# A change to a kernel

A Trainium2 kernel in raw Bass. Each change is traced through the code before it is run; then its result is given, and at the end why.

## The inputs

From the reference program:

~~~python
kernel_name = 'mk_flamingo_gated_d1_seqx_r2_a8a510'
~~~

The reference program's inputs, by name, type and shape:

~~~text
x: float32 [2, 2048, 512]
ctx_1024: float32 [2, 154, 512]
g_xattn: float32 [1]
g_ffn: float32 [1]
L0_ffn_gate_w: float32 [8, 512]
L0_ffn_expert_w: float32 [8, 512, 512]
~~~

## The kernel

This version passes the check below. Parts that the changes do not touch are left out, as marked.

~~~python
from contextlib import ExitStack
import concourse.bass as bass
from concourse import mybir
ALU = mybir.AluOpType
ACT = mybir.ActivationFunctionType
F32 = mybir.dt.float32
BF16 = mybir.dt.bfloat16
F16 = mybir.dt.float16
U32 = mybir.dt.uint32
I32 = mybir.dt.int32
AX = mybir.AxisListType
P = 128
BIG = 1e30
EPS = 1e-5
def flamingo_block(nc, x_d, ctx_d, gx_d, gf_d, gate_d, exp_d, out_d):
    B, T, C = x_d.shape
    S = ctx_d.shape[1]
    E = gate_d.shape[0]
    CH = C // P
    NT = B * T // P
    GT = 4
    NG = NT // GT
    GW = GT * P
    GB = NG // B
    ORDER = [b * GB + g for g in (0, GB - 1, 1, GB - 2) for b in range(B)]
    SM = P
# ... lines 27 to 35 stand in the diff
    W1 = W + 1
    TW = W1 + 5
    WORD = TW // 2 - 1
# ... lines 39 to 46 stand in the diff
    NC = -(-NS // CS)
# ... lines 48 to 53 left out
    SR3 = 96
    K = 2
    TB = NT // B
    KT = K * TB
    JT = KT + E - 1
    assert B == 2 and T >= P
    NX = GT
    UX = 4
    UY = 8
    UP = 2
    AHEAD = 11
    SEQ = [(0, j) for j in range(AHEAD)]
# ... lines 66 to 70 left out
    IDS, PARTS = 1, 3
    SETS = IDS + PARTS + 1
    LAST = E + 1
    G = E + 1
    x2_d = [nc.dram_tensor(f"x2_rows{b}", (T, C), F32, kind="Internal").ap() for b in range(B)]
    dist_d = nc.dram_tensor("dist_rows", (ROWS, T), F32, kind="Internal").ap()
    stop_d = nc.dram_tensor("stops", (P, NS), F32, kind="Internal").ap()
    with ExitStack() as ctx:
        def sb(name, shape, dt=F32):
            return ctx.enter_context(nc.sbuf_tensor(name, shape, dt))
        def sem(name):
            return ctx.enter_context(nc.semaphore(name))
        psum = ctx.enter_context(nc.psum_tensor("psum", [P, 8, 512], F32))
        x = sb("tokens", [P, NT, C])
        big = sb("big", [P, CH, B * T])
# ... lines 86 to 94 stand in the diff
        half = NT * C // 2
# ... lines 96 to 122 left out
        turnm, turnr = early[:, 0:HP], early[:, HP:2 * HP]
# ... lines 124 to 127 left out
        (cls, size, per, base, leave, inner, edge, outer, blk, sign, offs, offj, starts, inlane, jv, jcol) = (
            lv[:, k:k + 1] for k in range(16))
        last = sb("last_rows", [P, NB])
        flips = sb("flips", [P, P // 2])
        aab = sb("aab", [P, B])
# ... lines 133 to 136 left out
        cgx = sb("ctx_gate", [P, B, G])
# ... lines 138 to 144 stand in the diff
        side = sb("side", [P, B])
# ... lines 146 to 149 left out
        bigtile = prow[32:32 + PAD, :].bitcast(F32)[:, 0:T]
        ident = sb("ident", [P, P])
# ... lines 152 to 163 stand in the diff
        eps = sb("eps", [P, 1])
        gates = sb("gates", [P, 2])
# ... lines 166 to 179 stand in the diff
        stopr = work[:, 0:2, :].rearrange("p k c -> p (k c)")[:, 0:2 * (P + 160)].rearrange("p (k r) -> p k r", k=2)
        dsq, dst = work[:, 0:2, :], work[:, 2:4, :]
        gwT = sb("gwT", [P, CH, G])
        sc = sb("sc", [P, 4, NT])
        ssq, sd2 = bb, auxs
# ... lines 185 to 191 stand in the diff
            .rearrange("p (t e) -> p t e", e=E) for k in range(2))
        order = rf[:, NT * E + TB * G + 2 * TB * E:NT * E + TB * G + 3 * TB * E].rearrange("p (e t) -> p e t", e=E)
        tops = rf[:, NT * E + TB * G + 3 * TB * E:NT * E + TB * G + 3 * TB * E + 3 * TB].rearrange(
# ... lines 195 to 215 left out
        sl = NT * E + TB * G + 3 * TB * E + 3 * TB
# ... lines 217 to 229 left out
        earlier = sb("earlier", [P, P], BF16)
        onesq = sb("onesq", [P, P], BF16)
# ... lines 232 to 256 left out
        s_x = [sem(f"x_in{g}") for g in range(NG)]
        s_ctx = sem("ctx_in")
        s_ctr = sem("ctx_rest_in")
        s_gates = sem("gates_in")
        s_pad = sem("pads_out")
        s_const = sem("consts")
        s_pc = sem("pool_chain")
        s_vc = sem("dve_chain")
# ... lines 265 to 285 stand in the diff
        s_do = [sem(f"dist_out{i}") for i in range(2)]
# ... lines 287 to 293 left out
        s_code = sem("codes_laid")
# ... lines 295 to 301 left out
        s_w = [sem(f"expert_in{i}") for i in range(2)]
# ... lines 303 to 306 left out
        s_gc = sem("gate_centred")
        s_gt2 = sem("gate_turned")
        s_gwc = sem("gateT_copied")
        s_cg = sem("ctx_gate_summed")
# ... lines 311 to 319 stand in the diff
        s_fill = sem("entries_filled")
# ... lines 321 to 363 left out
        exp_v = exp_d.rearrange("e (k p) c -> e p k c", p=P)
        def seg(b, h):
            return PAD + (2 * b + h) * SEG
        def skewed(b, h, s0, n):
            row = seg(b, h) - (NB - 1) + s0
            at = dist_d[row:row + n, (NB - 1) * W:NB * W]
            return bass.AP(at.tensor, at.offset, [[T - W, NB], [T, n], [1, W]])
        def tile_of(t):
            return x[:, bass.ds(t, 1), :].rearrange("p o c -> p (o c)")
        def column_of(a, t, j):
# ... lines 374 to 381 stand in the diff
        SQUARED = [[], [], [16, 17], [18, 19], [20, 21, 22], [23, 24, 25], [26, 27], [28, 29, 30], [31]]
# ... lines 383 to 386 left out
        def bank(t):
# ... lines 388 to 393 stand in the diff
            for k in range(2 * B + 1):
                sp.dma_start(dist_d[k * SEG:k * SEG + PAD, :], bigtile[:, :]).then_inc(s_pad, 16)
            def distances_out(u):
                b, h, g = UNITS[u]
                at = (GB - 1 - g if h else g) * GW
                sp.wait_ge(s_dd, u + 1)
# ... lines 400 to 406 stand in the diff
                    sp.wait_ge(s_row, (k - DR + 1) * CS)
                for h in range(2):
                    for b in range(B):
# ... lines 410 to 428 stand in the diff
                sp.dma_start(x[:, GT * g:GT * g + GT, :], x_v[g]).then_inc(s_x[g], 16)
            sp.wait_ge(s_stop, 2)
            sp.dma_start(stop_d[:, :], stops[:, :]).then_inc(s_so, 16)
            sp.wait_ge(s_so, 16)
            for h in range(2):
                for b in range(B):
                    q = (2 * h + b) * NB
                    at = stop_d[q:q + 1, 0 if h else NB - 1:NS]
# ... lines 437 to 454 left out
            for g in range(GB, NG):
                sp.wait_ge(s_x1, GT * (g + 1))
                sp.dma_start(out_v[g], x[:, GT * g:GT * g + GT, :]).then_inc(s_out[g], 16)
        @block.gpsimd
# ... lines 459 to 464 stand in the diff
            nc.gpsimd.memset(zeros[:, :], 0.0).then_inc(s_const, 1)
            nc.gpsimd.memset(onesq[:, :], 1.0).then_inc(s_pc, 1)
            nc.gpsimd.iota(lanei[:, 0:1], [[0, 1]], base=0, channel_multiplier=1).then_inc(s_const, 1)
# ... lines 468 to 484 left out
            for b in range(B):
                cols = flips[:, b * NB:(b + 1) * NB]
                nc.gpsimd.affine_select(out=cols, in_=cols, compare_op=ALU.not_equal, fill=1.0,
                                        base=1 - P // 2 - (b + 1) * NB, pattern=[[1, NB]],
                                        channel_multiplier=1).then_inc(s_const, 1)
            for q in range(2 * B):
                if q:
                    pool.wait_ge(s_pc, 6 + q)
                nc.gpsimd.affine_select(out=last[:, :], in_=last[:, :], compare_op=ALU.not_equal, fill=1.0,
                                        base=1 - (q + 1) * NB, pattern=[[1, NB]], channel_multiplier=1).then_inc(
# ... lines 495 to 509 stand in the diff
                           allow_small_or_imprecise_dtypes=True).then_inc(s_late, 1)
# ... lines 511 to 522 stand in the diff
                n += 1
                pool.wait_ge(s_ctxv, n)
                for p0, p1 in (((0, SR3),), ((32, 64), (64, SR3)), ((64, SR3),))[k]:
                    nc.gpsimd.tensor_copy(srs[p0:p1, :, 0:C], ar[p0:p1, :, :]).then_inc(s_ctxv, 1)
                    n += 1
                    pool.wait_ge(s_ctxv, n)
                if k < 2:
# ... lines 530 to 532 left out
                    nc.gpsimd.tensor_tensor(ar[p0:SR3, :, :], ar[p0:SR3, :, :], srs[p0:SR3, :, 0:C],
                                            ALU.subtract).then_inc(s_ctxv, 1)
                    n += 2
                    pool.wait_ge(s_ctxv, n)
# ... lines 537 to 542 stand in the diff
            nc.gpsimd.tensor_copy(itab[:, :, TW - 1], along(base)).then_inc(s_tabk, 1)
# ... lines 544 to 548 left out
            pool.wait_ge(s_cgc, 3)
            nc.gpsimd.iota(tilen[:, :, :], [[1, JT], [0, KT]], base=0, channel_multiplier=0,
                           allow_small_or_imprecise_dtypes=True).then_inc(s_late, 1)
            nc.gpsimd.iota(keep[:, :], [[0, E], [1, KT]], base=0, channel_multiplier=0,
# ... lines 553 to 559 stand in the diff
                n += 1
                pool.wait_ge(s_cgp, n)
                for p0, p1 in (((0, SR3),), ((32, 64), (64, SR3)), ((64, SR3),))[k]:
                    nc.gpsimd.tensor_copy(srs[p0:p1, :, C:C + G], cgr[p0:p1, :, :]).then_inc(s_cgp, 1)
# ... lines 564 to 621 left out
        def _(v):
            chain = [0]
            def link(ins):
                chain[0] += 1
                ins.then_inc(s_vc, 1)
# ... lines 627 to 633 stand in the diff
            for k in range(3):
# ... lines 635 to 646 left out
                link(v.memset(outer[q * NB:q * NB + 1, :], BIG))
# ... lines 648 to 691 stand in the diff
# ... lines 692 to 709 left out
# ... lines 710 to 717 stand in the diff
# ... lines 718 to 747 left out
            def spread(ap, dims):
                return bass.AP(ap.tensor, ap.offset, [ap.ap[0]] + dims)
# ... lines 750 to 808 left out
            link(v.tensor_scalar(y, owns, per, CODE, ALU.mult, ALU.subtract))
            v.tensor_scalar(ok, y, 0.0, None, ALU.is_gt)
            link(v.tensor_scalar(z, y, sign, offs, ALU.mult, ALU.add))
# ... lines 812 to 820 stand in the diff
            v.tensor_copy(stopr[hl, 1, H - 1:H], jcol[hl, :])
            v.tensor_copy(stopr[hi, 1, H + 1:S], stopr[hi, 0, H:S - 1])
            link(v.tensor_copy(stopr[hi, 1, H:H + 1], jcol[hi, :]))
            for k in range(2):
                ins = v.tensor_copy(stopr[:, k, 160:160 + SR3].rearrange("p (j r) -> p j r", j=3)[:, :, 0:SR],
# ... lines 826 to 834 left out
            def cells(b, half, between=lambda: None):
# ... lines 836 to 844 left out
# ... lines 845 to 851 stand in the diff
            def lnk(ins):
                ln[0] += 1
                ins.then_inc(s_gt, 1)
# ... lines 855 to 861 left out
            def scales(b):
                ts = slice(b * TB, (b + 1) * TB)
                v.wait_ge(s_sd2, b + 1)
                lnk(v.reciprocal(rs2[:, ts], sd2[:, ts]))
                v.tensor_tensor(sc[:, 0, ts], sc[:, 0, ts], rs2[:, ts], ALU.mult).then_inc(s_dif, 1)
# ... lines 867 to 873 stand in the diff
                lnk(v.tensor_tensor(logit[:, :, :], ug[:, :, 0:E], xgs[:, ts, :], ALU.add))
                v.scalar_tensor_tensor(nm2[:, ts], ug[:, :, E], -1.0, mv[:, ts, 0], ALU.mult,
                                       ALU.subtract).then_inc(s_m2, 1)
# ... lines 877 to 1023 left out
# ... lines 1024 to 1030 stand in the diff
                              ctx_d[:, SM:S, :].rearrange("b p c -> p b c")).then_inc(s_ctr, 16)
            act.dma_start(gates[:, 0:1], bass.AP(gx_d.tensor, gx_d.offset, [[0, P], [1, 1]])).then_inc(s_gates, 16)
            act.dma_start(gates[:, 1:2], bass.AP(gf_d.tensor, gf_d.offset, [[0, P], [1, 1]])).then_inc(s_gates, 16)
            def roots(i):
                g = ORDER[i]
                act.wait_ge(s_stat, GT * (i + 1))
                if i == 0:
                    act.wait_ge(s_eps, 1)
                nc.scalar.activation(std[:, GT * g:GT * g + GT], mv[:, GT * g:GT * g + GT, 1], ACT.Sqrt,
                                     bias=eps[:, 0:1]).then_inc(s_std, 1)
            def context_turned(n):
# ... lines 1042 to 1065 stand in the diff
                                     accum_out=gmean[:, :]).then_inc(s_gc, 1)
                act.wait_ge(s_gc, 1)
# ... lines 1068 to 1085 stand in the diff
                if h:
# ... lines 1087 to 1139 stand in the diff
                got = psum[0:G, 3, 0:B * S]
                nc.scalar.mul(cgT[:, :, 0:SM], got.rearrange("p (b r) -> p b r", b=B)[:, :, 0:SM],
                              tgates[0:G, 0:1]).then_inc(s_cgc, 1)
                for b in range(B):
                    rest = psum[0:G, 3, b * S + SM:b * S + SM + 1]
                    nc.scalar.mul(cgT[:, b, SM:SM + SR3].rearrange("p (k r) -> p k r", k=3)[:, :, 0:SR],
                                  bass.AP(rest.tensor, rest.offset, [rest.ap[0], [0, 3], [1, SR]]),
                                  tgates[0:G, 0:1]).then_inc(s_cgc, 1)
# ... lines 1148 to 1155 stand in the diff
            def table(c):
# ... lines 1157 to 1161 left out
            def keep_last(s):
# ... lines 1163 to 1165 left out
                    act.wait_ge(s_mm, 2 * (m - MR + 1))
# ... lines 1167 to 1173 stand in the diff
                table(c)
# ... lines 1175 to 1243 left out
            for n in range(NSEQ):
# ... lines 1245 to 1258 left out
                if n == len(SQUARED) - 1:
# ... lines 1260 to 1349 stand in the diff
                    pe.wait_ge(s_w[e % 2], 16 * (e // 2 + 1))
                if n >= 2:
                    pe.wait_ge(s_wc, n - 1)
                for k in range(GT):
                    ins = nc.tensor.transpose(psum[:, n % 2, k * P:(k + 1) * P],
# ... lines 1355 to 1368 left out
            def keep_last(s):
# ... lines 1370 to 1373 left out
                nc.tensor.matmul(psum[0:P // 2, 7, 0:W], flips[:, :], mrow[:, m % MR, :],
# ... lines 1375 to 1382 stand in the diff
                            rows = aT[:, b, c, 0:H] if h == 0 else aT[:, b, c, H:S][:, ::-1]
                            ins = nc.tensor.matmul(psum[0:G, 3, b * S + h * H:b * S + (h + 1) * H], gwT[:, c, :], rows,
                                                   start=(c == 0), stop=(c == CH - 1))
                ins.then_inc(s_cg, 1)
            def ctx_gate_turn():
                pe.wait_ge(s_cgc, 3)
                for b in range(B):
                    nc.tensor.transpose(psum[:, 3, 320 + b * G:320 + (b + 1) * G], cgT[:, b, 0:SM], ident[0:G, 0:G])
# ... lines 1391 to 1402 stand in the diff
                    keep_last(s)
# ... lines 1404 to 1408 left out
# ... lines 1409 to 1417 stand in the diff
                                ident[0:P // 2, 0:P // 2]).then_inc(s_bestp, 1)
# ... lines 1419 to 1421 left out
            for a, at in enumerate((0, 160)):
                for k in range(2):
                    lo = (2 * a + k) * B
                    ins = nc.tensor.matmul(psum[:, 4, lo:lo + B], stopr[:, k, at:at + P], side[:, :],
                                           start=True, stop=True)
            ins.then_inc(s_end, 1)
# ... lines 1428 to 1434 stand in the diff
                    pe.wait_ge(s_p, 2 * (t // (TB // 2) + 1))
# ... lines 1436 to 1438 left out
                to = (t % TB) * 3 * G
# ... lines 1440 to 1544 left out
_OUTS = [((2, 2048, 512), 'float32')]
# ... lines 1546 to 1561 left out
    got = tuple(r.results[0][f"out_{i}_dram"] for i in range(len(_OUTS)))
    return got[0]
~~~

## The check

Each version is built for the chip and then run in the instruction-level simulator with its race detector on. The run must end, and the outputs must be finite and agree with the reference within bounds. A version can fail by a data race, a semaphore race, a deadlock, NaN or inf, wrong values, a read of memory that it has not written, or a refusal by the build. The simulator fills memory that was never written with NaN and refuses most reads of bytes that still belong to an earlier tile.

## Change 1, to the kernel above

~~~diff
--- before.py
+++ after.py
@@ -27,9 +27,7 @@
     SR = S - SM
     H = S // 2
     assert S == 2 * H and GB == 4
-    UNITS = [(b, g // 2, g) for g in (0, 3, 1, 2) for b in range(B)]
-    UNITS += [(b, h, g) for h, g in ((0, 2), (1, 1)) for b in range(B)]
-    UNITS += [(b, h, g) for h, g in ((0, 3), (1, 0)) for b in range(B)]
+    UNITS = [(i % B, h, ORDER[i] % GB) for i in range(NG) for h in range(2)]
     NU = len(UNITS)
     NB = 32
     W = T // NB
@@ -39,8 +37,7 @@
     NS = H + NB - 1
     PAD = NB
     HP = 80
-    GP = 96
-    HG = GP + E
+    SG = S + E
     SEG = HP + PAD
     ROWS = 2 * B * SEG + PAD
     CS = 8
@@ -86,9 +83,6 @@
         xT = big
         expT = big[:, :, :].rearrange("p c n -> p (c n)").rearrange("p (e c d) -> p e c d", e=E, c=CH)
         prow = sb("prow", [P, 2 * B * T], BF16)
-        BK = 3 * B * GT
-        bbT = prow[0:BK, 0:NG // 2 * P].rearrange("p (j n) -> p j n", n=P)
-        pick = prow[0:BK, NG // 2 * P:NG // 2 * P + B * GT * HP].rearrange("p (k m) -> p k m", m=HP)
         pmain = prow[:, 0:B * T].rearrange("p (b t) -> p b t", b=B)
         prest = prow[:, B * T:2 * B * T].rearrange("p (b t) -> p b t", b=B)
         flat = x[:, :, :].rearrange("p t c -> p (t c)")
@@ -138,7 +132,6 @@
         cgr = sb("ctx_gate_rest", [SR3, B, G])
         gmean = sb("gate_means", [P, 1])[64:64 + E, :]
         stops = flat[:, half + (2 * NS + 1) * TW // 2:half + (2 * NS + 1) * TW // 2 + NS]
-        xg = prow[GP:HG, :].bitcast(F32)
         gw = prow[64:64 + E, :].bitcast(F32)[:, 0:C]
         cgT = flat[0:G, dlo + DR * CS * W1:dlo + DR * CS * W1 + B * (SM + SR3)].rearrange("p (b r) -> p b r", b=B)
         assert B * (SM + SR3) <= C and dlo + DR * CS * W1 + C <= half and (2 * NS + 1) * TW // 2 + NS <= half
@@ -152,12 +145,13 @@
         ones = sb("ones", [1, P])
         am = sb("am", [P, B, C])
         ar = sb("ar", [P, B, C])
-        SA = H + HG
-        aTf = sb("aT", [P, max(B * CH * SA, C + JT * KT // 2 + K * TB * E)])
-        aT = aTf[:, 0:B * CH * SA].rearrange("p (b c n) -> p b c n", b=B, c=CH)
+        aTf = sb("aT", [P, max(B * CH * SG, C + JT * KT // 2 + K * TB * E)])
+        aT = aTf[:, 0:B * CH * SG].rearrange("p (b c n) -> p b c n", b=B, c=CH)
         junk = aTf[:, 0:C]
-        aam = sb("aam", [P, B])
-        aar = sb("aar", [SR, B])
+        cst = sb("ctx_stats", [P, 2, B, 6])
+        cmv = sb("ctx_moments", [P, 2, B, 2])
+        aa = sb("ctx_norms", [P, 2, B])
+        aam, aar = aa[:, 0, :], aa[0:SR, 1, :]
         auxs = sb("aux", [P, NT])
         sm = sb("sm", [P, B, 3, C + G], BF16)
         srs = sb("srs", [SR3, B, C + G], BF16)
@@ -166,14 +160,15 @@
         tgates = sb("tgates", [P, 2])
         stagef = sb("stage", [P, 2 * GT * C])
         stage = stagef[:, :].rearrange("p (h k c) -> p h k c", h=2, k=GT)
+        ctxc = stage[:, 0, :, :]
+        sq = stagef[:, GT * C:GT * C + 2 * GT * SG].rearrange("p (r k n) -> p r k n", r=2, k=GT)
         x2 = stagef[:, :].rearrange("p (n c) -> p n c", c=C)
         st6 = sb("st6", [P, NT, 6])
         mv = sb("mv", [P, NT, 2])
         std = sb("std", [P, NT])
         rstd = sb("rstd", [P, NT])
         bb = sb("bb", [P, NT])
-        bb3 = sb("bb_pieces", [P, NG // 2, BK])
-        bbp = sb("bb_piece", [P, 3, B, GT], BF16)
+        xgs = sb("x_gate", [P, NT, E])
         work = sb("work", [P, 4, GW])
         tmpq = work[:, 2, 0:3 * NS].rearrange("p (k s) -> p k s", k=3)
         held = work[:, 2:4, :].rearrange("p k c -> p (k c)").bitcast(F16).rearrange("p (k c) -> p k c", k=2)
@@ -185,7 +180,6 @@
         rs2 = sb("rs2", [P, NT])
         nm2 = sb("nm2", [P, NT])
         af, rf = (a[:, :, :].rearrange("p b c -> p (b c)") for a in (am, ar))
-        xgs = rf[:, 0:NT * E].rearrange("p (t e) -> p t e", e=E)
         ug = rf[:, NT * E:NT * E + TB * G].rearrange("p (t e) -> p t e", e=G)
         logit, seen = (
             rf[:, NT * E + TB * G + k * TB * E:NT * E + TB * G + (k + 1) * TB * E]
@@ -265,21 +259,20 @@
         s_ac = sem("act_chain")
         s_zero = sem("rest_rows_zeroed")
         s_ctxv = sem("ctx_parts")
+        s_ident = sem("identity_set")
+        s_cc = sem("ctx_centred")
+        s_aam = sem("ctx_norms")
         s_aab = sem("ctx_norms_turned")
-        s_aTz = sem("ctxT_tail_zeroed")
         s_eps = sem("eps_set")
         s_edge = sem("wave_border_set")
         s_aTp = sem("ctx_transposed")
         s_aT = sem("ctxT_copied")
         s_stat = sem("stats")
         s_std = sem("std")
-        s_xn = sem("xn")
-        s_bb = sem("bb")
         s_tr = sem("tr")
         s_tra = sem("tr_copied")
-        s_bbp = sem("bb_rows")
-        s_bbr = sem("bb_rows_copied")
-        s_pick = sem("bb_pick_set")
+        s_d1 = sem("products_by_token")
+        s_ev = sem("squares_by_token")
         s_d2 = sem("d2")
         s_dq = sem("dq")
         s_dd = sem("dd")
@@ -311,9 +304,7 @@
         s_cgw = sem("ctx_gate_weights")
         s_cgc = sem("ctx_gate_copied")
         s_cgp = sem("ctx_gate_pieces")
-        s_xgr = sem("x_gate_rows")
-        s_xg = sem("x_gate_turned")
-        s_xgs = sem("x_gate_scaled")
+        s_xgs = sem("x_gate_kept")
         s_lfill = sem("lane_numbers_laid")
         s_word = sem("word")
         s_next = sem("neighbour_word")
@@ -374,8 +365,10 @@
             return a[:, bass.ds(t, 1), j:j + 1].rearrange("p o c -> p (o c)")
         left = [min(q + 1, NB - 1) for q in range(NB)]
         right = [max(q - 1, 0) for q in range(NB)]
-        CONSTS = 17
-        TR = (0, 1, 5, 6)
+        CONSTS = 16
+        AHEADS = 4
+        TR = (0, 1, 2, 3)
+        AT = (4, 5, 6, 7)
         CG_AT = 0
         RING = (4, 5, 0, 1, 2, 3)
         AR = len(RING)
@@ -388,6 +381,7 @@
             return RING[t % AR] if t < TB else LATE[t - TB]
         @block.sync
         def _(sp):
+            sp.dma_start(am[:, :, :], ctx_d[:, 0:SM, :].rearrange("b p c -> p b c")).then_inc(s_ctx, 16)
             for g in ORDER:
                 sp.dma_start(x[:, GT * g:GT * g + GT, :], x_v[g]).then_inc(s_x[g], 16)
             sp.wait_ge(s_const, CONSTS)
@@ -400,7 +394,7 @@
                 sp.dma_start(dist_d[seg(b, h):seg(b, h) + HP, at:at + GW], dst[0:HP, u % 2, :]).then_inc(s_do[u % 2], 16)
             def chunk(k):
                 n = min(CS, NS - k * CS)
-                units = min(NU, 4 * (k + 1))
+                units = NU // 2 if k == 0 else NU
                 for i in range(2):
                     sp.wait_ge(s_do[i], 16 * (units // 2))
                 if k >= DR:
@@ -410,19 +404,15 @@
                         q = (2 * h + b) * NB
                         sp.dma_start(dring[q:q + NB, k % DR, 0:n, 1:W1], skewed(b, h, k * CS, n)).then_inc(
                             s_dr[k % DR], 16)
-            for u in range(7):
+            for u in range(NU // 2):
                 distances_out(u)
             sp.wait_ge(s_pad, 16 * (2 * B + 1))
-            sp.wait_ge(s_xn, GT * 7)
+            sp.wait_ge(s_tr, CH * (NG - 1))
+            sp.wait_ge(s_stat, GT * (NG - 1))
             chunk(0)
-            distances_out(7)
-            chunk(1)
-            for u in range(8, 12):
+            for u in range(NU // 2, NU):
                 distances_out(u)
-            chunk(2)
-            for u in range(12, NU):
-                distances_out(u)
-            for k in range(3, NC):
+            for k in range(1, NC):
                 chunk(k)
             sp.wait_ge(s_fill, len(FILLS))
             for g in range(GB):
@@ -459,6 +449,9 @@
         def _(pool):
             nc.gpsimd.memset(ar[0:SR3, :, :], 0.0).then_inc(s_zero, 1)
             nc.gpsimd.memset(ident[:, :], 0.0).then_inc(s_pc, 1)
+            pool.wait_ge(s_pc, 1)
+            nc.gpsimd.affine_select(out=ident[:, :], in_=ident[:, :], compare_op=ALU.not_equal, fill=1.0, base=0,
+                                    pattern=[[-1, P]], channel_multiplier=1).then_inc(s_ident, 1)
             for a in (turnm, turnr, flips, last):
                 nc.gpsimd.memset(a[:, :], 0.0).then_inc(s_pc, 1)
             nc.gpsimd.memset(ones[:, :], 1.0).then_inc(s_const, 1)
@@ -495,15 +488,6 @@
                     s_pc if q < 2 * B - 1 else s_const, 1)
             nc.gpsimd.affine_select(out=earlier[:, :], in_=onesq[:, :], compare_op=ALU.is_gt, fill=0.0, base=0,
                                     pattern=[[1, P]], channel_multiplier=-1).then_inc(s_const, 1)
-            nc.gpsimd.affine_select(out=ident[:, :], in_=ident[:, :], compare_op=ALU.not_equal, fill=1.0, base=0,
-                                    pattern=[[-1, P]], channel_multiplier=1).then_inc(s_const, 1)
-            one = onesq[0:BK, 0:1]
-            nc.gpsimd.affine_select(out=pick, in_=bass.AP(one.tensor, one.offset, [one.ap[0], [0, B * GT], [0, HP]]),
-                                    compare_op=ALU.is_ge, fill=0.0, base=0, pattern=[[-3, B * GT], [0, HP]],
-                                    channel_multiplier=1).then_inc(s_pick, 1)
-            pool.wait_ge(s_pick, 1)
-            nc.gpsimd.affine_select(out=pick, in_=pick, compare_op=ALU.is_ge, fill=0.0, base=2,
-                                    pattern=[[3, B * GT], [0, HP]], channel_multiplier=-1).then_inc(s_pick, 1)
             nc.gpsimd.iota(ticks[:, :], [[1, HT]], base=0, channel_multiplier=0,
                            allow_small_or_imprecise_dtypes=True).then_inc(s_late, 1)
             nc.gpsimd.iota(numbers[:, :, :], [[0, K], [P, TB]], base=0, channel_multiplier=1,
@@ -511,12 +495,8 @@
             nc.gpsimd.iota(down[:, :], [[-1, E]], base=E, channel_multiplier=0,
                            allow_small_or_imprecise_dtypes=True).then_inc(s_late, 1)
             nc.gpsimd.memset(gwT[:, :, E], 1.0 / C).then_inc(s_late, 1)
-            pool.wait_ge(s_tr, CH * NG)
-            pool.wait_ge(s_xn, NT)
-            pool.wait_ge(s_ctx, 16)
-            pool.wait_ge(s_ctr, 48)
-            pool.wait_ge(s_ac, 2 * B)
-            pool.wait_ge(s_aT, 2 * B)
+            pool.wait_ge(s_cc, 2)
+            pool.wait_ge(s_aam, 1)
             n = 0
             for k in range(3):
                 nc.gpsimd.tensor_copy(sm[:, :, k, 0:C], am[:, :, :]).then_inc(s_ctxv, 1)
@@ -537,6 +517,8 @@
             def along(a):
                 return bass.AP(a.tensor, a.offset, [a.ap[0], [0, NS]])
             pool.wait_ge(s_lane, 1)
+            pool.wait_ge(s_tr, CH * NG)
+            pool.wait_ge(s_stat, NT)
             nc.gpsimd.memset(itab[:, :, 0], 0.0).then_inc(s_tabk, 1)
             nc.gpsimd.tensor_copy(itab[:, :, 1], along(leave)).then_inc(s_tabk, 1)
             nc.gpsimd.memset(itab[:, :, W + 2:TW - 1], 0.0).then_inc(s_tabk, 1)
@@ -553,7 +535,7 @@
                            allow_small_or_imprecise_dtypes=True).then_inc(s_late, 1)
             pool.wait_ge(s_late, 6)
             nc.gpsimd.tensor_scalar(keep[:, :], keep[:, :], 1.0, None, ALU.min).then_inc(s_late, 1)
-            pool.wait_ge(s_cgc, 5)
+            pool.wait_ge(s_cgc, 7)
             n = 0
             for k in range(3):
                 nc.gpsimd.tensor_copy(sm[:, :, k, C:C + G], cgx[:, :, :]).then_inc(s_cgp, 1)
@@ -627,7 +609,6 @@
                 v.wait_ge(s_vc, chain[0])
             v.memset(eps[:, :], EPS).then_inc(s_eps, 1)
             v.memset(bigtile[:, :], BIG).then_inc(s_const, 1)
-            v.memset(aT[:, :, :, S:SA], 0.0).then_inc(s_aTz, 1)
             link(v.memset(edge, BIG))
             for q in range(2 * B):
                 link(v.memset(edge[q * NB:q * NB + NB - 1, :], 0.0))
@@ -648,44 +629,69 @@
             for q in range(2 * B):
                 b = q % B
                 v.memset(side[q * NB:(q + 1) * NB, b:b + 1], 1.0)
-            def stats(i, ks):
+            def ctx_centred(r):
+                a = am if r == 0 else ar[0:SR3, :, :]
+                n = P if r == 0 else SR3
+                if r == 0:
+                    v.wait_ge(s_ctx, 16)
+                else:
+                    v.wait_ge(s_ctr, 48)
+                for b in range(B):
+                    ins = v.bn_stats(cst[0:n, r, b, :], a[:, b, :])
+                link(ins)
+                for b in range(B):
+                    ins = v.bn_aggr(cmv[0:n, r, b, :], cst[0:n, r, b, :])
+                link(ins)
+                for b in range(B):
+                    ins = v.tensor_scalar(ctxc[0:n, 2 * r + b, :], a[:, b, :], cmv[0:n, r, b, 0:1], None, ALU.subtract)
+                ins.then_inc(s_cc, 1)
+            def ctx_norms():
+                link(v.tensor_tensor(aa[:, :, :], cmv[:, :, :, 0], cmv[:, :, :, 0], ALU.mult))
+                link(v.tensor_tensor(aa[:, :, :], aa[:, :, :], cmv[:, :, :, 1], ALU.add))
+                v.tensor_scalar(aa[:, :, :], aa[:, :, :], float(C), None, ALU.mult).then_inc(s_aam, 1)
+            def stats(i):
                 g = ORDER[i]
+                sl = slice(GT * g, GT * g + GT)
                 v.wait_ge(s_x[g], 16)
-                for k in ks:
+                for k in range(GT):
                     ins = v.bn_stats(st6[:, GT * g + k, :], x[:, GT * g + k, :])
-                if ks[-1] == GT - 1:
-                    link(ins)
-                    for k in range(GT):
-                        v.bn_aggr(mv[:, GT * g + k, :], st6[:, GT * g + k, :]).then_inc(s_stat, 1)
-            def norm(i):
+                link(ins)
+                for k in range(GT):
+                    ins = v.bn_aggr(mv[:, GT * g + k, :], st6[:, GT * g + k, :])
+                    ins.then_inc(s_stat, 1)
+                v.wait_ge(s_stat, GT * (i + 1))
+                link(v.tensor_scalar(bb[:, sl], mv[:, sl, 1], EPS, None, ALU.add))
+                link(v.reciprocal(bb[:, sl], bb[:, sl]))
+                link(v.tensor_scalar(bb[:, sl], bb[:, sl], -float(C) * EPS, float(C), ALU.mult, ALU.add))
+            def squares_by_token(i):
                 g = ORDER[i]
                 sl = slice(GT * g, GT * g + GT)
                 v.wait_ge(s_std, i + 1)
                 link(v.reciprocal(rstd[:, sl], std[:, sl]))
                 if i >= 2:
-                    v.wait_ge(s_tr, CH * (i - 1))
+                    v.wait_ge(s_d2, 2 * (i - 1))
                 for k in range(GT):
                     t = GT * g + k
-                    v.tensor_scalar(stage[:, i % 2, k, :], x[:, t, :], mv[:, t, 0:1], rstd[:, t:t + 1],
-                                    ALU.subtract, ALU.mult).then_inc(s_xn, 1)
-            def by_batch(a):
-                return a.rearrange("p (b t) -> p b t", b=B)
-            def squared_norms(j):
-                ts = slice(GT * ORDER[2 * j], GT * ORDER[2 * j] + GT)
-                var = mv[:, :, :].rearrange("p (b t) k -> p b t k", b=B)[:, :, ts, 1]
-                rs, aux, bbs = by_batch(rstd[:, :])[:, :, ts], by_batch(auxs[:, :])[:, :, ts], by_batch(bb[:, :])[:, :, ts]
-                link(v.tensor_tensor(aux, var, rs, ALU.mult))
-                link(v.scalar_tensor_tensor(bbs, aux, float(C), rs, ALU.mult, ALU.mult))
-                for k in range(3):
-                    link(v.tensor_copy(bbp[:, k, :, :], bbs))
-                    if k < 2:
-                        link(v.tensor_tensor(bbs, bbs, bbp[:, k, :, :], ALU.subtract))
-                v.tensor_copy(bb3[:, j, :].rearrange("p (b t k) -> p k b t", k=3, b=B), bbp[:, :, :, :]).then_inc(s_bb, 1)
-            for i in range(NG):
-                stats(i, range(GT))
-                norm(i)
-                if i % 2:
-                    squared_norms(i // 2)
+                    got = psum[:, 4 + k // 2, k % 2 * SG:(k % 2 + 1) * SG]
+                    v.wait_ge(s_d1, GT * i + k + 1)
+                    v.tensor_scalar(sq[:, i % 2, k, :], got, rstd[:, t:t + 1], bb[:, t:t + 1],
+                                    ALU.mult, ALU.add).then_inc(s_ev, 1)
+                    if k % 2:
+                        v.tensor_copy(xgs[:, t - 1:t + 1, :],
+                                      psum[:, 4 + k // 2, 0:2 * SG].rearrange("p (k n) -> p k n", n=SG)[:, :, S:SG]).then_inc(
+                            s_xgs, 1)
+            v.memset(cmv[:, :, :, :], 0.0).then_inc(s_vc, 1)
+            chain[0] += 1
+            v.wait_ge(s_vc, chain[0])
+            ctx_centred(0)
+            ctx_centred(1)
+            ctx_norms()
+            for i in range(3):
+                stats(i)
+            for i in range(AHEADS):
+                squares_by_token(i)
+                if i + 3 < NG:
+                    stats(i + 3)
             v.wait_ge(s_const, CONSTS)
             v.tensor_copy(columns[:, :], counting[:, 1:W1])
             link(v.tensor_scalar(third[:, :], thirds[:, :], 0.0, None, ALU.is_ge))
@@ -710,8 +716,12 @@
             for k, f in enumerate((1.0, -0.5, -4.0 * W)):
                 ins = v.tensor_scalar(eye[:, k, :], ident[:, :], f, None, ALU.mult)
             ins.then_inc(s_lane, 1)
+            for i in range(AHEADS, NG):
+                squares_by_token(i)
+                if i + 3 < NG:
+                    stats(i + 3)
             dedge = flat[:, dlo:dlo + DR * CS * W1].rearrange("p (n w) -> p n w", w=W1)[:, :, 0]
-            v.wait_ge(s_xn, NT)
+            v.wait_ge(s_tr, CH * NG)
             link(v.memset(dedge, 0.0))
             link(v.tensor_scalar(dedge, dedge, edge, None, ALU.add))
             for s in range(NS):
@@ -812,9 +822,6 @@
             link(v.scalar_tensor_tensor(ok, y, float(W1), ok, ALU.is_le, ALU.mult))
             v.tensor_tensor(stops[0:P // 2, :], z[0:P // 2, :], ok[0:P // 2, :], ALU.mult).then_inc(s_stop, 1)
             v.tensor_tensor(stops[P // 2:P, :][:, ::-1], z[P // 2:P, :], ok[P // 2:P, :], ALU.mult).then_inc(s_stop, 1)
-            v.wait_ge(s_xg, 1)
-            v.tensor_tensor(xgs[:, :, :], psum[:, 2, 0:NT * E].rearrange("p (t e) -> p t e", e=E),
-                            spread(std[:, 0:1], [[1, NT], [0, E]]), ALU.mult).then_inc(s_xgs, 1)
             hi = slice(P // 2, P)
             v.wait_ge(s_si, 16 * 2 * B)
             v.tensor_copy(stopr[hl, 1, 0:H - 1], stopr[hl, 0, 1:H])
@@ -845,7 +852,7 @@
                 for k, rows in enumerate((pmain, prest)):
                     v.wait_ge(s_held, n + k + 1)
                     v.tensor_tensor(rows[:, b, cols], held[:, k, :], ticks[:, :], ALU.is_equal).then_inc(s_p, 1)
-            v.wait_ge(s_ac, 2 * B + 1)
+            v.wait_ge(s_ac, 1)
             cells(0, 0)
             cells(0, 1)
             ln = [0]
@@ -867,7 +874,7 @@
             def choose(b, between=lambda: None):
                 ts = slice(b * TB, (b + 1) * TB)
                 v.wait_ge(s_u, TB * (b + 1))
-                v.wait_ge(s_xgs, 1)
+                v.wait_ge(s_xgs, 2 * NG)
                 v.tensor_reduce(ug[:, :, :], psum[:, 6, 0:TB * 3 * G].rearrange("p (t j e) -> p t e j", j=3, e=G),
                                 AX.X, ALU.add).then_inc(s_ur, 1)
                 v.wait_ge(s_ur, b + 1)
@@ -1024,7 +1031,6 @@
         @block.scalar
         def _(act):
             act.dma_start(gw[:, :], gate_d).then_inc(s_gin, 16)
-            act.dma_start(am[:, :, :], ctx_d[:, 0:SM, :].rearrange("b p c -> p b c")).then_inc(s_ctx, 16)
             act.wait_ge(s_zero, 1)
             for k in range(3):
                 act.dma_start(ar[32 * k:32 * k + SR, :, :],
@@ -1042,24 +1048,14 @@
                 b, r = n % B, n // B
                 act.wait_ge(s_aTp, n + 1)
                 lo, cnt = (0, SM) if r == 0 else (SM, SR)
-                got = psum[:, 2 + n % 2, 0:CH * cnt].rearrange("p (c i) -> p c i", c=CH)
+                got = psum[:, AT[n], 0:CH * cnt].rearrange("p (c i) -> p c i", c=CH)
                 if r == 0:
                     nc.scalar.mul(aT[:, b, :, 0:H], got[:, :, 0:H], -2.0)
                 nc.scalar.mul(aT[:, b, :, S + H - lo - cnt:S + H - max(lo, H)][:, :, ::-1],
                               got[:, :, max(lo, H) - lo:cnt], -2.0).then_inc(s_aT, 1)
-            def context_norms():
-                for a, aa, n in ((am, aam, SM), (ar, aar, SR)):
-                    if n == SM:
-                        act.wait_ge(s_ctx, 16)
-                    else:
-                        act.wait_ge(s_ctr, 48)
-                    for b in range(B):
-                        nc.scalar.activation(dst[0:n, 0, :], a[0:n, b, :], ACT.Square,
-                                             accum_out=aa[0:n, b:b + 1]).then_inc(s_ac, 1)
-                        act.wait_ge(s_ac, (b + 1) + (B if n == SR else 0))
             def context_norms_turned():
                 act.wait_ge(s_aab, 1)
-                nc.scalar.copy(aab[0:HP, :], psum[0:HP, 7, 0:B]).then_inc(s_aab, 1)
+                nc.scalar.copy(aab[0:HP, :], psum[0:HP, 7, P:P + B]).then_inc(s_aab, 1)
             def gate_centred():
                 act.wait_ge(s_gin, 16)
                 nc.scalar.activation(dst[64:64 + E, 1, :], gw[:, :], ACT.Copy, scale=-1.0 / C,
@@ -1068,18 +1064,14 @@
                 nc.scalar.activation(gw[:, :], gw[:, :], ACT.Identity, bias=gmean[:, 0:1]).then_inc(s_gc, 1)
             def gate_turned():
                 act.wait_ge(s_gt2, 1)
-                act.wait_ge(s_aTz, 1)
-                got = psum[:, 7, 64:64 + CH * E].rearrange("p (c e) -> p c e", c=CH)
+                got = psum[:, 6, P:P + CH * E].rearrange("p (c e) -> p c e", c=CH)
                 for b in range(B):
-                    nc.scalar.copy(aT[:, b, :, H + GP:H + HG], got).then_inc(s_gwc, 1)
+                    nc.scalar.copy(aT[:, b, :, S:SG], got).then_inc(s_gwc, 1)
                 nc.scalar.copy(gwT[:, :, 0:E], got).then_inc(s_gwc, 1)
             def copy(i, c):
                 g = ORDER[i]
                 act.wait_ge(s_tr, CH * i + c + 1)
                 nc.scalar.copy(xT[:, c, g * GW:(g + 1) * GW], psum[:, TR[c], :]).then_inc(s_tra, 1)
-            def bb_row(j):
-                act.wait_ge(s_bbp, j + 1)
-                nc.scalar.copy(bbT[:, j, :], psum[0:BK, 4, 0:P]).then_inc(s_bbr, 1)
             def distances(u):
                 b, h, g = UNITS[u]
                 act.wait_ge(s_d2, u + 1)
@@ -1087,53 +1079,48 @@
                     act.wait_ge(s_aab, 2)
                 if u >= 2:
                     act.wait_ge(s_dd, u - 1)
-                nc.scalar.activation(dsq[0:HP, u % 2, :], psum[0:HP, 2 + u % 2, :], ACT.Relu,
+                nc.scalar.activation(dsq[0:HP, u % 2, :], psum[0:HP, 6 + u % 2, :], ACT.Relu,
                                      bias=(aab if h else aam)[0:HP, b:b + 1]).then_inc(s_dq, 1)
                 act.wait_ge(s_dq, u + 1)
                 if u >= 2:
                     act.wait_ge(s_do[u % 2], 16 * (u // 2))
                 to = dst[0:HP, u % 2, :]
                 nc.scalar.activation(to[:, ::-1] if h else to, dsq[0:HP, u % 2, :], ACT.Sqrt).then_inc(s_dd, 1)
-                if h:
-                    at = (b * GB + g) * GW
-                    nc.scalar.copy(xg[:, at:at + GW], psum[GP:HG, 2 + u % 2, :]).then_inc(s_xgr, 1)
+            gate_centred()
             roots(0)
             for n in range(B):
                 context_turned(n)
-            for i in range(NG):
+            for c in range(CH):
+                copy(0, c)
+            for n in range(B, 2 * B):
+                context_turned(n)
+            gate_turned()
+            context_norms_turned()
+            roots(1)
+            for i in range(1, NG):
                 for c in range(CH):
                     copy(i, c)
-                if i == 0:
-                    for n in range(B, 2 * B):
-                        context_turned(n)
                 if i + 1 < NG:
                     roots(i + 1)
-                else:
-                    for e in range(2):
-                        act.dma_start(stage[:, e, :, :], exp_v[e]).then_inc(s_w[e], 16)
-                if i == 0:
-                    context_norms()
-                    gate_centred()
-                if i % 2:
-                    bb_row(i // 2)
-                if i >= 1:
-                    distances(i - 1)
-                if i == 1:
-                    context_norms_turned()
-                if i == 2:
-                    gate_turned()
+                if i >= 2:
+                    for h in range(2):
+                        distances(2 * (i - 2) + h)
+            act.dma_start(stage[:, 0, :, :], exp_v[0]).then_inc(s_w[0], 16)
             def codes_laid(k):
                 if k == 0:
-                    act.wait_ge(s_xn, NT)
+                    act.wait_ge(s_stat, NT)
                     act.wait_ge(s_lane, 1)
                 n0, n1 = k * (NS + 1) // 4, (k + 1) * (NS + 1) // 4
                 nc.scalar.copy(words[:, n0:n1, 0:W1 + 1], bass.AP(codes[:, :].tensor, codes[:, :].offset,
                                                                   [codes[:, :].ap[0], [0, n1 - n0], [1, W1 + 1]])).then_inc(
                     s_code, 1)
-            for u in range(NG - 1, NU):
+            for u in range(NU - 4, NU):
                 distances(u)
-                if u >= NG + 1 and u < NG + 5:
-                    codes_laid(u - NG - 1)
+                if u % 2 == 0:
+                    codes_laid((u - NU + 4) // 2)
+            act.dma_start(stage[:, 1, :, :], exp_v[1]).then_inc(s_w[1], 16)
+            for k in (2, 3):
+                codes_laid(k)
             def ctx_gate():
                 act.wait_ge(s_cg, 1)
                 act.wait_ge(s_cgw, 1)
@@ -1148,8 +1135,10 @@
             def ctx_gate_rows():
                 act.wait_ge(s_cg, 2)
                 for to, n, at in ((cgx, P, 320), (cgr, SR3, 352)):
-                    nc.scalar.mul(to[:, :, :].rearrange("p b e -> p (b e)"), psum[0:n, 3, at:at + B * G],
+                    nc.scalar.mul(to[:, :, 0:E], psum[0:n, 3, at:at + B * G].rearrange("p (b e) -> p b e", e=G)[:, :, 0:E],
                                   -0.5).then_inc(s_cgc, 1)
+                for r, (to, n) in enumerate(((cgx, P), (cgr, SR3))):
+                    nc.scalar.mul(to[:, :, E], cmv[0:n, r, :, 0], tgates[0:n, 0:1]).then_inc(s_cgc, 1)
             def expert_in(n):
                 act.wait_ge(s_wt, n + 1)
                 nc.scalar.copy(expT[:, n // CH, n % CH, :], psum[:, n % 2, :]).then_inc(s_wc, 1)
@@ -1167,7 +1156,7 @@
                 nc.scalar.mul(mrow[:, m % MR, :], rring[:, s % RR, 1:W1], last[:, m:m + 1]).then_inc(s_mk, 1)
             act.wait_ge(s_gates, 32)
             nc.scalar.activation(tgates[:, :], gates[:, :], ACT.Tanh).then_inc(s_ac, 1)
-            act.wait_ge(s_ac, 2 * B + 1)
+            act.wait_ge(s_ac, 1)
             for c in range(NC):
                 for s in range(max(H - 1, c * CS), min(NS, (c + 1) * CS)):
                     keep_last(s)
@@ -1260,90 +1249,76 @@
                     shares(1)
         @block.tensor
         def _(pe):
-            pe.wait_ge(s_const, CONSTS)
-            pe.wait_ge(s_ctx, 16)
             def context(n):
                 b, r = n % B, n // B
-                if n == B:
-                    pe.wait_ge(s_ctr, 48)
-                a, cnt = (am, SM) if r == 0 else (ar, SR)
-                if n >= 2:
-                    pe.wait_ge(s_aT, n - 1)
+                pe.wait_ge(s_cc, r + 1)
+                cnt = SM if r == 0 else SR
                 for c in range(CH):
-                    ins = nc.tensor.transpose(psum[:, 2 + n % 2, c * cnt:(c + 1) * cnt], a[0:cnt, b, c * P:(c + 1) * P],
+                    ins = nc.tensor.transpose(psum[:, AT[n], c * cnt:(c + 1) * cnt], ctxc[0:cnt, n, c * P:(c + 1) * P],
                                               ident[0:cnt, 0:cnt])
                 ins.then_inc(s_aTp, 1)
             def context_norms():
-                pe.wait_ge(s_ac, 2 * B)
-                nc.tensor.matmul(psum[0:HP, 7, 0:B], turnm[:, :], aam[:, :], start=True, stop=False)
-                nc.tensor.matmul(psum[0:HP, 7, 0:B], turnr[0:SR, :], aar[:, :], start=False, stop=True).then_inc(s_aab, 1)
+                pe.wait_ge(s_const, CONSTS)
+                pe.wait_ge(s_aam, 1)
+                nc.tensor.matmul(psum[0:HP, 7, P:P + B], turnm[:, :], aam, start=True, stop=False)
+                nc.tensor.matmul(psum[0:HP, 7, P:P + B], turnr[0:SR, :], aar, start=False, stop=True).then_inc(s_aab, 1)
             def gate():
                 pe.wait_ge(s_gc, 2)
-                pe.wait_ge(s_aab, 2)
+                pe.wait_ge(s_aTp, 2 * B)
                 for k in range(CH):
-                    ins = nc.tensor.transpose(psum[:, 7, 64 + k * E:64 + (k + 1) * E], gw[:, k * P:(k + 1) * P],
+                    ins = nc.tensor.transpose(psum[:, 6, P + k * E:P + (k + 1) * E], gw[:, k * P:(k + 1) * P],
                                               ident[64:64 + E, 64:64 + E])
                 ins.then_inc(s_gt2, 1)
             def transposes(i):
-                pe.wait_ge(s_xn, GT * (i + 1))
+                g = ORDER[i]
+                pe.wait_ge(s_x[g], 16)
                 for c in range(CH):
                     if i:
                         pe.wait_ge(s_tra, CH * (i - 1) + c + 1)
                     for k in range(GT):
                         ins = nc.tensor.transpose(psum[:, TR[c], k * P:(k + 1) * P],
-                                                  stage[:, i % 2, k, c * P:(c + 1) * P], ident[:, :])
+                                                  x[:, GT * g + k, c * P:(c + 1) * P], ident[:, :])
                     ins.then_inc(s_tr, 1)
-            def bb_turn(j):
-                pe.wait_ge(s_bb, j + 1)
-                if j:
-                    pe.wait_ge(s_bbr, j)
-                nc.tensor.transpose(psum[0:BK, 4, 0:P], bb3[:, j, :], ident[:, :]).then_inc(s_bbp, 1)
-            def products(u, turn=None):
-                b, h, g = UNITS[u]
-                j = ORDER.index(b * GB + g) // 2
-                at = (b * GB + g) * GW
-                if u >= 2:
-                    pe.wait_ge(s_dq, u - 1)
-                    was = sum(h for _, h, _ in UNITS[:u - 1])
-                    if was:
-                        pe.wait_ge(s_xgr, was)
-                m = HG if h else HP
-                if h:
-                    pe.wait_ge(s_gwc, B)
-                to = psum[:, 2 + u % 2, :]
-                for c in range(CH):
-                    ins = nc.tensor.matmul(to[0:m, :], aT[:, b, c, h * H:h * H + m], xT[:, c, at:at + GW],
-                                           start=(c == 0), stop=(c == CH - 1))
-                    if c == 0 and turn is not None:
-                        bb_turn(turn)
-                    if c == CH - 2:
-                        if turn is not None or u == 0:
-                            pe.wait_ge(s_bbr, j + 1)
-                        if u == 0:
-                            pe.wait_ge(s_pick, 2)
-                        for k in range(GT):
-                            nc.tensor.matmul(to[0:HP, k * P:(k + 1) * P], pick[:, b * GT + k, :], bbT[:, j, :],
-                                             start=False, stop=False)
-                ins.then_inc(s_d2, 1)
+            def products(i):
+                b, at = ORDER[i] // GB, ORDER[i] * GW
+                pe.wait_ge(s_tra, CH * (i + 1))
+                for k in range(GT):
+                    if i and k % 2 == 0:
+                        pe.wait_ge(s_ev, GT * (i - 1) + k + 2)
+                        pe.wait_ge(s_xgs, 2 * (i - 1) + k // 2 + 1)
+                    to = psum[:, 4 + k // 2, k % 2 * SG:(k % 2 + 1) * SG]
+                    for c in range(CH):
+                        ins = nc.tensor.matmul(to, xT[:, c, at + k * P:at + (k + 1) * P], aT[:, b, c, :],
+                                               start=(c == 0), stop=(c == CH - 1))
+                    ins.then_inc(s_d1, 1)
+            def turned_back(i):
+                pe.wait_ge(s_ev, GT * (i + 1))
+                for h in range(2):
+                    if i:
+                        pe.wait_ge(s_dq, 2 * (i - 1) + h + 1)
+                    for k in range(GT):
+                        ins = nc.tensor.transpose(psum[0:HP, 6 + h, k * P:(k + 1) * P], sq[:, i % 2, k, h * H:h * H + HP],
+                                                  ident[:, :])
+                    ins.then_inc(s_d2, 1)
+            pe.wait_ge(s_ident, 1)
             for n in range(B):
                 context(n)
             transposes(0)
             for n in range(B, 2 * B):
                 context(n)
+            gate()
+            context_norms()
+            transposes(1)
             pe.wait_ge(s_aT, 2 * B)
-            pe.wait_ge(s_aTz, 1)
-            for i in range(1, NG + 1):
-                if i < NG:
-                    transposes(i)
-                else:
-                    pe.wait_ge(s_tra, CH * NG)
-                products(i - 1, i // 2 if i % 2 else None)
-                if i == 1:
-                    context_norms()
-                if i == 2:
-                    gate()
-            for u in range(NG, NU):
-                products(u)
+            pe.wait_ge(s_gwc, B + 1)
+            pe.wait_ge(s_aab, 2)
+            for i in range(NG):
+                products(i)
+                if i:
+                    turned_back(i - 1)
+                if i + 2 < NG:
+                    transposes(i + 2)
+            turned_back(NG - 1)
             def expert_turn(n):
                 e, c = n // CH, n % CH
                 if c == 0:
@@ -1375,8 +1350,6 @@
                                  start=(m == 0), stop=(m == NB - 1)).then_inc(s_mm, 1)
             def ctx_gate():
                 pe.wait_ge(s_late, 4)
-                pe.wait_ge(s_gwc, B + 1)
-                pe.wait_ge(s_dq, NU)
                 for b in range(B):
                     for h in range(2):
                         for c in range(CH):
@@ -1391,12 +1364,8 @@
                     ins = nc.tensor.transpose(psum[0:SR3, 3, 352 + b * G:352 + (b + 1) * G], cgT[:, b, SM:SM + SR3],
                                               ident[0:G, 0:G])
                 ins.then_inc(s_cg, 1)
-            def x_gate(t):
-                ins = nc.tensor.transpose(psum[:, 2, t * E:(t + 1) * E], xg[:, t * P:(t + 1) * P],
-                                          ident[GP:HG, GP:HG])
-                if t == NT - 1:
-                    ins.then_inc(s_xg, 1)
-            pe.wait_ge(s_tra, CH * NG)
+            pe.wait_ge(s_dq, NU)
+            pe.wait_ge(s_xgs, 2 * NG)
             pe.wait_ge(s_lane, 1)
             for c in range(NC):
                 for s in range(max(H - 1, c * CS), min(NS, (c + 1) * CS)):
@@ -1409,9 +1378,6 @@
                 if c < E:
                     for n in range(CH):
                         expert_turn(CH * c + n)
-                else:
-                    for t in range(6 * (c - E), min(6 * (c - E) + 6, NT)):
-                        x_gate(t)
             pe.wait_ge(s_best, 1)
             nc.tensor.transpose(psum[0:1, 4, P:P + 2 * NB], best[0:P // 2, 0:1], ident[0:P // 2, 0:P // 2])
             nc.tensor.transpose(psum[0:1, 4, P + 2 * NB:P + 4 * NB], best[0:P // 2, 1:2],
@@ -1428,7 +1394,6 @@
             pe.wait_ge(s_ctxv, 11)
             pe.wait_ge(s_cgp, 11)
             pe.wait_ge(s_wc, CH * E)
-            pe.wait_ge(s_xgs, 1)
             def gated(t):
                 b = t // TB
                 if t % (TB // 2) == 0:
~~~

### Trace

1. Hunks in order.
- UNITS is rebuilt from ORDER; SG=S+E replaces GP/HG.
- bbT, pick, xg and bb3 go.
- aT shrinks to SG columns. cst, cmv, aa, ctxc, sq and a separate xgs appear.
- Semaphores s_ident, s_cc, s_aam, s_d1, s_ev are added; s_xn, s_bb*, s_pick, s_aTz, s_xg* leave.
- CONSTS is 16. TR is banks 0-3, AT is banks 4-7.
- Sync: context load first, chunk gating changed.
- Pool: ident is set early, with new waits.
- Vector: context centring and norms, stats, squares_by_token.
- Scalar: copies from AT, gate from bank 6, norms from bank 7, distances from banks 6 and 7, cgx column E from cmv.
- Tensor: raw x transposes, products into banks 4 and 5, transposes back into 6 and 7.

2. Sizes. `expT` with e=E over 16384 columns, filled 512 at a time, gives E=8 and SG=S+8. `B*S` must end before column 320 of bank 3, so S<=160 and two SG blocks take at most 336 of 512 columns. With H<=80 the slice `h*H:h*H+HP` ends at H+80; it is inside SG when H>=72, and HP=80 is consistent with that. sq takes `2*GT*SG`, at most 1344 floats, from float 2048 of a 4096-float stage, and ctxc is the first 2048, so they are disjoint. aT shrinks while xgs adds 1024 bytes; the total cannot be formed.

3. Arithmetic. Is x without normalisation enough? The product is -2 x·(a - mean a), scaled by rstd, which equals -2 xn·a. `bb` becomes C - C*EPS/(var+EPS), which is |xn|². `aa` is C*(mean²+var), the raw context norm. The gate weights are centred, so the raw xgs matches the old value multiplied by std. Centring zeroes the 1/C column, and `mul(to[:, :, E], cmv[0:n, r, :, 0], tgates...)` restores the mean. s_cgc counts 3+2+2=7, which Pool waits for. The values hold.

4. Never-written bytes. cmv is set to zero whole before bn_aggr fills 128 or 96 rows, so aa is complete. ar rows up to 96 are zeroed by Pool and loaded by three DMAs, 48 on s_ctr. ident moved out of s_const: PE waits s_ident, and Vector reaches `eye` only after s_d1, which follows PE's wait. CONSTS drops by exactly that one increment. Closed.

5. Chunk 0. Are eight units enough? ORDER%4 is 0,0,3,3,1,1,2,2, so units 0-7 hold g=0 and g=3 for both halves and batches. Steps 0-7 touch real rows only in lanes 24-31, columns 0-511: g=0 for h=0, and g=3 for h=1. Covered. The dring in x: s_tr 28 and s_stat 28 leave only group 6, tiles 24-27, beyond `half`. `dedge` waits s_tr 32. Closed.

6. Deadlock. Vector's first stretch runs squares 0-3 and stats up to 6, giving s_stat 28. PE reaches transposes(6) after products(4), which needs s_ev 16 at most, so chunk 0 can start and distances_out(8) follows. Scalar's distances(10) waits s_do[0]>=80, which unit 8 supplies. squares(2) waits s_d2>=2 from turned_back(0); squares(7) waits 12. turned_back(1) waits s_dq 1 and 2, given by Scalar at i=2. No cycle in the printed lines; the middle Vector block is partly left out.

7. Slots. sq slot i%2 is rewritten after turned_back(i-2). Bank 6+h is rewritten after s_dq 2(i-1)+h+1. Expert 1 overwrites sq only after distances(15), which follows s_d2 16. Expert 0 overwrites ctxc after s_aTp 4 has been seen. These hold.

8. Banks 4 and 5 between trips. `pe.wait_ge(s_ev, GT * (i - 1) + k + 2)` and the s_xgs wait at even k cover both blocks of the bank from trip i-1. For i=1, k=0: s_ev>=2, s_xgs>=1; k=2: s_ev>=4, s_xgs>=2. Good.

9. Banks 4 and 5 within a trip. Does anything hold PE at odd k? For i=0, k=0, PE writes bank 4 columns 0:SG and the last matmul increments s_d1 to 1. Vector waits `s_d1, GT * i + k + 1` = 1 and reads those columns with tensor_scalar. PE goes straight to k=1: no wait applies, since the condition is `k % 2 == 0`, and four matmuls write bank 4 columns SG:2SG. The two accesses are on different engines, same bank and same quadrants, with nothing ordering them. The Trainium skill (PSUM page) says a TensorE write and a VectorE read of one bank and quadrant at once raise PSUM_COLLISION, even at disjoint columns. The bytes are disjoint, so only a bank-level rule catches it. It recurs for k=2/3 in bank 5 and in all eight trips.

10. Gate in bank 6. Context n=2 goes to bank 6 columns 0:CH*SR; Scalar reads it on s_aTp>=3. `gate()` writes bank 6 from column 128 after s_gc 2 and `s_aTp, 2 * B`, the latter PE's own counter. Scalar finishes gate_centred first, so s_gc is 2 early. No wait on s_aT 3 stands before those writes, so Scalar's read and PE's write of bank 6 may coincide. context_norms likewise writes bank 7 column 128 while Scalar may be reading context n=3 there; its waits are s_const and s_aam only. The earlier gate waited `s_aab, 2` before touching bank 7, whose columns were disjoint too.

11. After the loop, `s_dq, NU` and `s_xgs, 2 * NG` precede reuse of banks 7 and 4; s_tra 32 was waited in products(7), which frees 0-3. No further fault there.

12. Weighing. Arithmetic, counts and slots hold on the printed lines. The unordered same-bank accesses of steps 9 and 10 remain; step 10 comes first in program order, while step 9 is nearly certain on any schedule, because PE starts k=1 as soon as s_d1 releases Vector. The forecast is a PSUM bank conflict reported as a race. The doubt is whether the detector judges by bank or by bytes.

Verdict before the run: it fails with a data race (chance of passing: 42 in 100).

### Result

The version failed with a data race.

~~~text
PsumBankConflict: PSUM bank conflict (core 0): Activation READ(psum) and the earlier PE WRITE(psum) both use PSUM bank 6, partitions 0-31, and nothing orders them: the earlier instruction is PE instruction #36 and engine Activation is only synchronized with PE instructions through #28.
Prior Instruction I-4372 :  PE Matmult out=[dt.float32@psum_set+3224:[[4096, 128], [1, 8]]] in=[dt.float32@ident_set+8256:[[128, 8], [1, 8]], dt.float32@prow_set+262528:[[4096, 8], [1, 128]]] start_tensor_calc=True stop_tensor_calc=True is_transpose=True tile_size=(32, 128) tile_position=(64, 0)  update:S[gate_turned]++1
Current Instruction I-3236 : ACT Activation wait:S[ctx_transposed]>=3 out=[dt.float32@aT_set+102:[[1392, 128], [162, 4], [-1, 26]]] in=[dt.float32@psum_set+3072:[[4096, 128], [1, 104]], 0, -2, 0] func=ActivationFunctionType.Identity  update:S[ctxT_copied]++1
~~~

## Trying a fix

Step 10 found it: PE #36 is the last transpose of `gate()`, at 3224 in bank 6; Activation, synchronized through #28, reads context 2 at 3072. A wait on `s_aT` is missing, which also shields bank 7. Step 9's banks 4 and 5 need a paired `s_d1` wait.

~~~diff
--- before.py
+++ after.py
@@ -674,5 +674,5 @@
                     t = GT * g + k
                     got = psum[:, 4 + k // 2, k % 2 * SG:(k % 2 + 1) * SG]
-                    v.wait_ge(s_d1, GT * i + k + 1)
+                    v.wait_ge(s_d1, GT * i + k // 2 * 2 + 2)
                     v.tensor_scalar(sq[:, i % 2, k, :], got, rstd[:, t:t + 1], bb[:, t:t + 1],
                                     ALU.mult, ALU.add).then_inc(s_ev, 1)
@@ -1265,5 +1265,5 @@
             def gate():
                 pe.wait_ge(s_gc, 2)
-                pe.wait_ge(s_aTp, 2 * B)
+                pe.wait_ge(s_aT, 2 * B)
                 for k in range(CH):
                     ins = nc.tensor.transpose(psum[:, 6, P + k * E:P + (k + 1) * E], gw[:, k * P:(k + 1) * P],
~~~

Scalar raises `s_aT` to 4 before it needs anything from `gate()`, so PE's wait cannot close a cycle. It precedes the writes to banks 6 and 7. Vector now reads a bank after both of its blocks are written, and odd k in `products` waits for nothing from Vector. Next-trip writes already wait on `s_ev` and `s_xgs`. The remaining risk is a later fault that this early stop hid, in left-out lines or in the values. Chance of passing: 77 in 100.

The patched version passed the check.

The pass confirms both waits together; neither hunk was tested alone, and the patched version was not run on a chip. The patch cures the fault in banks 6 and 7 and, by the code, that of step 9. It gives up overlaps: the gate's transposes, and `context_norms()` and `transposes(1)` behind them on PE, with the copies that Scalar makes up to the last context, and Vector's first read of a bank with PE's second block. The later `pe.wait_ge(s_aT, 2 * B)` before `products` is now redundant.

## Why change 1 failed

The deciding rule is bank × quadrant, not bytes: the Trainium skill's PSUM page states it, and the message applies it by bank and partitions. A count that PE itself raised, such as `s_aTp`, does not say that Scalar has read. Before the change the contexts used banks 2 and 3, and the gate used bank 7 behind `s_aab, 2`. The same rule holds for step 9's two blocks of one bank. On a chip, by that page, reads that coincide with the write raise `PSUM_COLLISION` and mostly return wrong data; whether they coincide was not run.

The trace in hindsight. The forecast of a data race was right, and step 10 decided it. The doubt in step 12, bank or bytes, is settled: the checker objected to disjoint columns of one bank.

Step 9's conflict in banks 4 and 5 was not reached by the failing run. It stands in the code of change 1, and the patched version removes it. Step 1's `s_xg*` is too wide: `s_xgr` and `s_xg` leave, but `s_xgs` stays with a new label. Step 12's "nearly certain on any schedule" for step 9 was a guess. Step 6 left part of the Vector block unseen; the pass showed no deadlock there.

To carry over. When a change lets two engines use the same PSUM bank and quadrant, look for semaphore order, direct or through other waits, from the completion of one access to the start of the other; neither disjoint columns nor a wait on a counter that only the waiting engine raises orders the two.
